# A change to a kernel

A Trainium2 kernel in raw Bass. Each change is traced through the code before it is run; then its result is given, and at the end why.

## The inputs

From the reference program:

~~~python
kernel_name = 'mk_macaron_d1_jaxref_r8_aea259'
_drawn_inputs = setup_inputs
def setup_inputs(seed: int=0):
    np.random.seed(seed)
    _w = jnp.asarray
    def _L0_attn_setup():
        import jax, jax.numpy as jnp
        import numpy as np
        NUM_HEADS = 16
        key = jax.random.key(seed)
        ks = jax.random.split(key, 11)
        B, S, D = (4, 128, 128)
        M = 128
        hd = D // NUM_HEADS
        s = 0.02
        return {'x': jax.random.normal(ks[0], (B, S, D), jnp.float32), 'Wq': jax.random.normal(ks[1], (D, D), jnp.float32) * s, 'bq': jax.random.normal(ks[2], (D,), jnp.float32) * s, 'Wk': jax.random.normal(ks[3], (D, D), jnp.float32) * s, 'bk': jax.random.normal(ks[4], (D,), jnp.float32) * s, 'Wv': jax.random.normal(ks[5], (D, D), jnp.float32) * s, 'bv': jax.random.normal(ks[6], (D,), jnp.float32) * s, 'Wo': jax.random.normal(ks[7], (D, D), jnp.float32) * s, 'bo': jax.random.normal(ks[8], (D,), jnp.float32) * s, 'rel_k': jax.random.normal(ks[9], (2 * M + 1, hd), jnp.float32), 'rel_v': jax.random.normal(ks[10], (2 * M + 1, hd), jnp.float32)}
    _L0_attn_in = _L0_attn_setup()
    def _L0_ffn_setup():
        import jax, jax.numpy as jnp
        import numpy as np
        HIDDEN = 128
        INTER = 512
        key = jax.random.key(seed)
        k1, k2, k3, k4, k5 = jax.random.split(key, 5)
        hidden_states = jax.random.normal(k1, (4, 256, HIDDEN), dtype=jnp.float32)
        W1 = jax.random.normal(k2, (HIDDEN, INTER), dtype=jnp.float32) * (1.0 / np.sqrt(HIDDEN))
        b1 = jax.random.normal(k3, (INTER,), dtype=jnp.float32) * 0.02
        W2 = jax.random.normal(k4, (INTER, HIDDEN), dtype=jnp.float32) * (1.0 / np.sqrt(INTER))
        b2 = jax.random.normal(k5, (HIDDEN,), dtype=jnp.float32) * 0.02
        return {'hidden_states': hidden_states, 'W1': W1, 'b1': b1, 'W2': W2, 'b2': b2}
    _L0_ffn_in = _L0_ffn_setup()
    _d = {'L0_attn_x': _L0_attn_in['x'], 'L0_attn_Wq': _L0_attn_in['Wq'], 'L0_attn_bq': _L0_attn_in['bq'], 'L0_attn_Wk': _L0_attn_in['Wk'], 'L0_attn_bk': _L0_attn_in['bk'], 'L0_attn_Wv': _L0_attn_in['Wv'], 'L0_attn_bv': _L0_attn_in['bv'], 'L0_attn_Wo': _L0_attn_in['Wo'], 'L0_attn_bo': _L0_attn_in['bo'], 'L0_attn_rel_k': _L0_attn_in['rel_k'], 'L0_attn_rel_v': _L0_attn_in['rel_v'], 'L0_ffn_W1': _L0_ffn_in['W1'], 'L0_ffn_b1': _L0_ffn_in['b1'], 'L0_ffn_W2': _L0_ffn_in['W2'], 'L0_ffn_b2': _L0_ffn_in['b2']}
    _x0 = _d['L0_attn_x']
    _d['L0_attn_x'] = jax.random.normal(jax.random.fold_in(jax.random.key(seed), 1), (8, 512, 128), dtype=_x0.dtype)
    del _x0
    return _d
def setup_inputs(seed=0):
    import zlib
    import numpy as np
    out = dict(_drawn_inputs(seed))
    spreads = {}
    factors = {'L0_attn_Wq': 6.465,
     'L0_attn_bq': 8.0,
     'L0_attn_Wk': 8.0,
     'L0_attn_bk': 8.0,
     'L0_attn_Wv': 7.096,
     'L0_attn_bv': 8.0,
     'L0_attn_bo': 3.181,
     'L0_attn_rel_k': 5.117,
     'L0_ffn_b1': 5.104,
     'L0_ffn_b2': 3.433}
    for name, (base, spread) in spreads.items():
        noise = np.random.default_rng([zlib.crc32(name.encode()), seed]).standard_normal(out[name].shape)
        drawn = base * np.exp(spread * noise) if base else spread * noise
        out[name] = jnp.asarray(drawn.astype(out[name].dtype))
    for name, factor in factors.items():
        out[name] = (out[name] * factor).astype(out[name].dtype)
    return out
~~~

## The kernel

This version passes the check below. Parts that the changes do not touch are left out, as marked.

~~~python
from contextlib import ExitStack
import numpy as np
import concourse.bass as bass
from concourse import mybir
F32 = mybir.dt.float32
BF16 = mybir.dt.bfloat16
ALU = mybir.AluOpType
ACT = mybir.ActivationFunctionType
AX = mybir.AxisListType
RMAX = bass.bass_isa.ReduceOp.max
P = 128
B, S, D = 8, 512, 128
H, HD = 16, 8
INTER = 512
REL = 128
NC = S // P
UQ = 32
UPG = P // UQ
UPB = S // UQ
COLS = H * UQ
EPS = 1e-5
SCALE = float(HD) ** -0.5
PAIRS = [(0, 0), (0, 1), (0, 2), (1, 0), (1, 1), (1, 2), (2, 0), (2, 1)]
NP = len(PAIRS)
Q_ROWS = [slice(0, 3), slice(3, 6), slice(6, 8)]
K_ROWS = [slice(0, 7, 3), slice(1, 8, 3), slice(2, 6, 3)]
HALF = NP * HD
TR0, TRW = 512, 1024
TV0 = 2 * P - 1
TVW = 3 * P
OCT = 8
NO = P // OCT
SUM_ROW = 3 * HD
def seat(h):
    return (h // 3, h % 3, 0) if h < 12 else (h - 12, 0, 1)
BY_QUADRANT = sorted(range(H), key=lambda h: (seat(h)[2], seat(h)[1], seat(h)[0]))
UP, DOWN = 1, 2
LAST_T = 3 * NC
KEYS, QUERIES, VALUES = LAST_T + 1, LAST_T + 2, LAST_T + 3
NSTAGE = LAST_T + 4
def by_act(k):
    return sum(1 for s in range(k + 1) if s <= LAST_T and s % 3 != DOWN or s in (KEYS, QUERIES))
ACT_STAGES = by_act(NSTAGE - 1)
def stages_at(t):
    if t % 2 == 0 and 2 <= t <= 2 * NC + 2:
        return [(3 * t // 2 - 3,), (3 * t // 2 - 2,), (3 * t // 2 - 1,)]
    return [(), (VALUES,) if t == VALUES_AT else (), ()]
NORMS = NC + 1
VALUES_AT = 2 * NC + 3
K_SLOT = 2 * NC + 3
Q_SLOT = 2 * NC + 3
QEO_SLOT = Q_SLOT + 2
V_RAW_SLOT = VALUES_AT + 1
V_SLOT = 3
TAIL = 10
def constants():
    p = np.arange(P)
    ident = np.eye(P, dtype=np.float32)
    sel = np.zeros((P, 3, 32), np.float32)
    for place in range(3):
        sel[p, place, HD * place + p % HD] = 1
    spread = np.zeros((P, 2, P), np.float32)
    for region in range(2):
        place = (p % 32) // HD if region == 0 else 0 * p
        spread[p - p % 32 + SUM_ROW + np.where(place < 3, place, 0), region, p] = 1
    own = np.zeros((P, 2, OCT), np.float32)
    own[p, p // 64, 7 - (p % 64) // 8] = 1
    part = np.zeros((P, 3), np.float32)
    part[p, [PAIRS[r % NP][1] for r in p]] = 1
    return np.ascontiguousarray(np.concatenate(
        [ident, spread.reshape(P, -1), sel.reshape(P, -1), own.reshape(P, -1), part], axis=1))
CW = constants().shape[1]
ZEROED = 7
def build(nc, x, wqT, wkT, wvT, woT, bq, bk, bv, bo, relkT, relv, w1, b1, w2, b2, cst, out):
    with ExitStack() as ctx:
        def sb(name, shape, dt=F32):
            return ctx.enter_context(nc.sbuf_tensor(name, shape, dt))
        def ps(name, shape):
            return ctx.enter_context(nc.psum_tensor(name, shape, F32))
        def sem(name):
            return ctx.enter_context(nc.semaphore(name))
        stack_k = nc.dram_tensor("stack_k", (2, H, HD, NP, S), BF16).ap()
        stack_q = nc.dram_tensor("stack_q", (2, H, HD, NP, S), BF16).ap()
        stack_qe = nc.dram_tensor("stack_qe", (2, H, HD, NP, S), BF16).ap()
        stack_qo = nc.dram_tensor("stack_qo", (2, H, HD, NP, S), BF16).ap()
        relv_ext = nc.dram_tensor("relv_ext", (2 * TV0 + 1, HD), F32).ap()
        w1_sb = sb("w1_sb", [P, INTER])
        w2_sb = sb("w2_sb", [P, NC, D])
        wq_sb, wk_sb, wv_sb = (sb(n, [P, D]) for n in ("wq_sb", "wk_sb", "wv_sb"))
        wo_sb = sb("wo_sb", [P, 2, D])
        b1_sb = sb("b1_sb", [P, NC])
        bq_sb, bk_sb = sb("bq_sb", [P, 1]), sb("bk_sb", [P, 1])
        bv_sb, bo_sb, b2_sb = sb("bv_sb", [P, D]), sb("bo_sb", [P, D]), sb("b2_sb", [P, D])
        b2_half = sb("b2_half", [P, D])
        relv_far = sb("relv_far", [P, 2, HD])
        cst_sb = sb("cst_sb", [P, CW])
        ident = cst_sb[:, 0:P]
        spread = cst_sb[:, P:3 * P].rearrange("p (a b) -> p a b", a=2)
        sel = cst_sb[:, 3 * P:3 * P + 96].rearrange("p (a b) -> p a b", a=3)
        own = cst_sb[:, 3 * P + 96:3 * P + 96 + 2 * OCT].rearrange("p (a b) -> p a b", a=2)
        part = cst_sb[:, 3 * P + 96 + 2 * OCT:CW]
        tr = sb("tr", [P, TRW], BF16)
        tv = sb("tv", [P, TVW * HD])
        x_in = sb("x_in", [P, NC, D])
# ... lines 105 to 119 left out
        qf, kf = sb("qf", [P, S]), sb("kf", [P, S])
        qp, kp = sb("qp", [P, 3, S], BF16), sb("kp", [P, 3, S], BF16)
# ... lines 122 to 129 left out
        mtmp = sb("mtmp", [P, 2, H, UQ])
        mx = [sb(f"mx{i}", [P, COLS]) for i in range(2)]
        mall = [sb(f"mall{i}", [P, COLS]) for i in range(2)]
        rown = sb("rown", [P, H, P])
        trf = rown[:, 0:TRW // P, :].rearrange("p a b -> p (a b)")
        trr = rown[:, TRW // P:2 * TRW // P, :].rearrange("p a b -> p (a b)")
        trp = mtmp[:, 0].rearrange("p h q -> p (h q)").bitcast(BF16)
        o_sb, rden, attT = (sb(n, [P, 2, P]) for n in ("o_sb", "rden", "attT"))
        ps_s = ps("ps_s", [P, NC * COLS])
        ps_r = ps("ps_r", [P, 512])
        ps_o = ps("ps_o", [P, 512])
        ps_a = ps("ps_a", [P, 512])
        ps_b = ps("ps_b", [P, 512])
        c_loaded = sem("c_loaded")
# ... lines 144 to 155 left out
        q_split, k_split = sem("q_split"), sem("k_split")
# ... lines 157 to 159 left out
        k_stored, q_stored = sem("k_stored"), sem("q_stored")
# ... lines 161 to 166 left out
        shifted = sem("shifted")
        exped = sem("exped")
        v_used = sem("v_used")
        rel_done = sem("rel_done")
        masked = sem("masked")
        o_done = sem("o_done")
        o_copied, spread_done = sem("o_copied"), sem("spread_done")
        wo_zeroed, ones_set = sem("wo_zeroed"), sem("ones_set")
        rden_made, att_made = sem("rden_made"), sem("att_made")
        post_mm = sem("post_mm")
        x2_made = sem("x2_made")
        xn3T_made, h3_made = sem("xn3T_made"), sem("h3_made")
        xf_made, fin_made = sem("xf_made"), sem("fin_made")
# ... lines 180 to 182 left out
        out_t = out.rearrange("b (t p) d -> b t p d", p=P)
        loads = [
            (w1_sb[:], w1), (w2_sb[:], w2.rearrange("(c p) d -> p c d", p=P)),
            (wq_sb[:], wqT), (wk_sb[:], wkT), (wv_sb[:], wvT),
            (b1_sb[:], b1), (bq_sb[:], bq), (bk_sb[:], bk),
            (bv_sb[:], bv), (bo_sb[:], bo), (b2_sb[:], b2), (cst_sb[:], cst),
        ]
        NEARW = 2 * REL + 1
# ... lines 191 to 193 left out
                loads.append((trf[HALF * n + NP * d:HALF * n + NP * (d + 1), j0:j0 + NEARW],
                              relkT[d:d + 1, :].to_broadcast([NP, NEARW])))
        far_rows = [relv[0:1, :], relv[2 * REL:2 * REL + 1, :]]
        N_LOADS = len(loads) + 3 + 8
        block = ctx.enter_context(nc.Block())
        def every_batch(e, body, tail):
            body(0, 0, True)
            with e.Fori(0, (B - 2) // 2) as n:
                body(2 * n + 1, 1, True)
                body(2 * n + 2, 0, True)
            body(B - 1, 1, False)
            tail(B - 1)
        def at_least(e, s, n):
            if not isinstance(n, int) or n > 0:
                e.wait_ge(s, n)
        def stands_alone(e):
            e.sem_inc(wait_held, 1)
        def live(G):
            return not isinstance(G, int) or 0 <= G < B * NC
        @block.sync
        def _(sp):
            sp.dma_start(x_in[:], x_t[0]).then_inc(x_loaded, 16)
            mid = TV0 - REL
            sp.dma_start(relv_ext[mid:mid + NEARW, :], relv).then_inc(ext_made, 16)
            sp.dma_start(relv_ext[0:mid, :], bass.AP(relv.tensor, 0, [[0, mid], [1, HD]])).then_inc(ext_made, 16)
            sp.dma_start(relv_ext[mid + NEARW:, :],
                         bass.AP(relv.tensor, 2 * REL * HD, [[0, mid], [1, HD]])).then_inc(ext_made, 16)
            for dst, src in loads:
                sp.dma_start(dst, src).then_inc(c_loaded, 16)
            sp.wait_ge(wo_zeroed, 1)
            for quad in range(4):
                sp.dma_start(wo_sb[32 * quad:32 * quad + SUM_ROW, 0, :],
                             woT[SUM_ROW * quad:SUM_ROW * (quad + 1), :]).then_inc(c_loaded, 16)
                sp.dma_start(wo_sb[32 * quad:32 * quad + HD, 1, :],
                             woT[4 * SUM_ROW + HD * quad:4 * SUM_ROW + HD * (quad + 1), :]).then_inc(c_loaded, 16)
            for n in range(2):
                sp.dma_start(relv_far[:, n, :],
                             bass.AP(relv.tensor, n * 2 * REL * HD, [[0, P], [1, HD]])).then_inc(c_loaded, 16)
            sp.wait_ge(ext_made, 48)
            sp.dma_start(tv[:], bass.AP(relv_ext.tensor, 0, [[HD, P], [1, TVW * HD]])).then_inc(c_loaded, 16)
            def store_stacks(b, par):
                at_least(sp, k_split, 4 * b + 4)
                for i, pairs in enumerate(K_ROWS):
                    sp.dma_start(stack_k[par].rearrange("h d c s -> (h d) c s")[:, pairs],
                                 kp[:, i:i + 1, :].to_broadcast([P, len(range(NP)[pairs]), S])).then_inc(k_stored, 16)
                at_least(sp, qeo_made, b + 1)
                for i, pairs in enumerate(Q_ROWS):
                    for dst, src in ((stack_q, qp), (stack_qe, qe), (stack_qo, qo)):
                        sp.dma_start(dst[par].rearrange("h d c s -> (h d) c s")[:, pairs],
                                     src[:, i:i + 1, :].to_broadcast([P, len(range(NP)[pairs]), S])
                                     ).then_inc(q_stored, 16)
                sp.wait_ge(k_stored, 48 * (b + 1))
                for hp in range(2):
                    sp.dma_start(k2[par][HALF * hp:HALF * hp + HALF],
                                 stack_k[par].rearrange("(a hp) d c s -> hp (d c) a s", hp=2)[hp]).then_inc(k_ready, 16)
                sp.wait_ge(q_stored, 144 * (b + 1))
            def load_queries(b, par, g):
                at_least(sp, scored, 4 * UPG * (NC * b + g - 1))
                q = slice(P * g, P * g + P)
                for hp in range(2):
                    rows = slice(HALF * hp, HALF * hp + HALF)
                    sp.dma_start(qh[rows, g % 2].rearrange("r (a hp) q -> r hp a q", hp=2)[:, hp],
                                 stack_q[par].rearrange("(a hp) d c s -> hp (d c) a s", hp=2)[hp][:, :, q]
                                 ).then_inc(q_ready[g % 2], 16)
                    sp.dma_start(qq[rows, g % 2],
                                 (stack_qe, stack_qo)[hp][par].rearrange("h d c s -> (d c) h s")[:, :, q]
                                 ).then_inc(q_ready[g % 2], 16)
            def store_out(b, back):
                G = NC * b - back
                if not live(G):
                    return
                at_least(sp, fin_made, G + 1)
                stands_alone(sp)
                bb, g = b - (back + NC - 1) // NC, (-back) % NC
                sp.dma_start(out_t[bb, g], out_sb[g % 2][:]).then_inc(out_stored[g % 2], 16)
# ... lines 269 to 272 left out
            def body(b, par, more):
                if more:
                    at_least(sp, x1_made, 2 * NC * (b + 1))
                    stands_alone(sp)
                    sp.dma_start(x_in[:], x_t[b + 1]).then_inc(x_loaded, 16)
                store_out(b, 3)
                load_queries(b, par, 2)
                store_out(b, 2)
                load_queries(b, par, 3)
                store_out(b, 1)
                if more:
                    store_stacks(b + 1, 1 - par)
                    load_queries(b + 1, 1 - par, 0)
                store_out(b, 0)
                if more:
                    load_queries(b + 1, 1 - par, 1)
            def tail(b):
                for back in (-1, -2, -3):
                    store_out(b, back)
                for i in range(2):
                    sp.wait_ge(out_stored[i], 16 * B * NC // 2)
            every_batch(sp, body, tail)
        @block.tensor
        def _(pe):
            def stage(b, k):
                n = NSTAGE * b + k
                m, part_k = divmod(k, 3)
                if k <= LAST_T and part_k == 0:
                    if m == 0:
                        at_least(pe, v_made, b)
                    else:
                        at_least(pe, xn_made[1], NC * b + m)
                    if m < NC:
                        at_least(pe, xn_made[0], NC * b + m + 1)
                else:
                    at_least(pe, pre_act, ACT_STAGES * b + by_act(k - 1))
                if k == VALUES:
                    for c in range(NC):
                        mm = pe.matmul(ps_a[:, P * c:P * c + P], xn2T[:, P * c:P * c + P], wv_sb[:],
                                       start=True, stop=True)
                elif k > LAST_T:
                    mm = pe.matmul(ps_a[:], (wk_sb if k == KEYS else wq_sb)[:], xn2T[:], start=True, stop=True)
                elif part_k == 0:
                    if m < NC:
                        mm = pe.transpose(ps_a[:, 0:P], xn1[:], ident)
                    if m > 0:
                        mm = pe.transpose(ps_a[:, P:2 * P], xn2[:], ident)
                elif part_k == UP:
                    for i in range(NC):
                        mm = pe.matmul(ps_a[:, P * i:P * i + P], w1_sb[:, P * i:P * i + P], xn1T[:],
                                       start=True, stop=True)
                else:
                    for i in range(NC):
                        mm = pe.matmul(ps_a[:, 0:D], hT[:, i, :], w2_sb[:, i, :], start=(i == 0), stop=(i == NC - 1))
                mm.then_inc(pre_mm, 1)
# ... lines 328 to 354 left out
            def values(b, g, G, half):
                if half == 0:
                    at_least(pe, exped, UPG * (G + 1))
                    at_least(pe, o_copied, G)
                if g == 0:
                    at_least(pe, v_laid, 8 * b + 4 * half + 4)
                for c in range(2 * half, 2 * half + 2):
                    v = v_far if abs(c - g) > 1 else v_pad
                    for n, h in enumerate(BY_QUADRANT):
                        quad, _, region = seat(h)
                        mm = pe.matmul(ps_o[32 * quad:32 * quad + 32, P * region:P * region + P], v[:, c, h, :],
                                       w[g % 2][:, c, h, :], start=(c == 0 and n < 4), stop=False,
                                       skip_group_check=True)
                if half == 1:
                    mm.then_inc(v_used, 1)
            def spread_sums(G):
                at_least(pe, o_copied, G + 1)
                at_least(pe, fin_made, G)
                for region in range(2):
                    mm = pe.matmul(ps_b[:, P * region:P * region + P], spread[:, region, :], o_sb[:, region, :],
                                   start=True, stop=True)
                mm.then_inc(spread_done, 1)
            def relative(g, G, half, ops=range(NO // 4)):
                at_least(pe, masked, 2 * G + half)
                at_least(pe, exped, UPG * G + 2 * (half + 1))
                for op in ops:
                    near = [c for c in range(NC) if abs(c - g) <= 1]
                    for c in near:
                        for jj in range(2):
                            oc = NO // 2 * half + 2 * op + jj
                            i0 = P * (c - g) - OCT * oc + TV0 - (OCT - 1)
                            mm = pe.matmul(ps_r[64 * jj:64 * jj + 64, P * op:P * op + P],
                                           tv[:, HD * i0:HD * (i0 + OCT)],
                                           w[g % 2][:, c, :, OCT * oc:OCT * oc + OCT],
                                           start=(c == near[0]), stop=(c == near[-1]))
                if ops[-1] == NO // 4 - 1:
                    mm.then_inc(rel_done, 1)
            def select(G):
                at_least(pe, masked, 2 * G + 2)
                for h in BY_QUADRANT:
                    quad, place, region = seat(h)
                    mm = pe.matmul(ps_o[32 * quad:32 * quad + 32, P * region:P * region + P], sel[:, place, :],
                                   rown[:, h, :], start=False, stop=(region == 1), skip_group_check=True)
                mm.then_inc(o_done, 1)
            def after(G, k):
                if k == 0:
                    at_least(pe, att_made, G + 1)
                    for region in range(2):
                        mm = pe.matmul(ps_b[:, 0:D], attT[:, region, :], wo_sb[:, region, :],
                                       start=(region == 0), stop=(region == 1))
                elif k == 1:
                    at_least(pe, xn_made[2], G + 1)
                    mm = pe.transpose(ps_b[:, 0:P], xn3[:], ident)
                elif k == 2:
                    at_least(pe, xn3T_made, G + 1)
                    for i in range(NC):
                        mm = pe.matmul(ps_b[:, P * i:P * i + P], w1_sb[:, P * i:P * i + P], xn3T[:],
                                       start=True, stop=True)
                else:
                    at_least(pe, h3_made, G + 1)
                    for i in range(NC):
                        mm = pe.matmul(ps_b[:, 0:D], h3T[:, i, :], w2_sb[:, i, :], start=(i == 0), stop=(i == NC - 1))
                mm.then_inc(post_mm, 1)
            def slot(b, par, t, more):
                g, j = divmod(t, UPG)
                G = NC * b + g
# ... lines 421 to 433 left out
                    if live(G - 2):
                        select(G - 2)
                elif j == 1:
                    if live(G - 2):
                        spread_sums(G - 2)
                    if live(G - 1):
                        relative(vg, G - 1, 0, range(2, NO // 4))
                        values(vb, vg, G - 1, 0)
                elif j == 2:
                    if live(G - 1):
                        values(vb, vg, G - 1, 1)
                    if live(G - 2):
                        after(G - 2, 0)
                else:
                    if live(G - 2):
                        after(G - 2, 1)
                    if live(G - 1):
                        relative(vg, G - 1, 1)
                    if live(G - 2):
                        after(G - 2, 2)
                for k in end:
                    stage(b + 1, k)
            pe.wait_ge(c_loaded, 16 * N_LOADS)
            for k in range(NSTAGE):
                stage(0, k)
            pe.wait_ge(tr_step, 11)
            def body(b, par, more):
                for t in range(UPB):
                    slot(b, par, t, more)
            def tail(b):
                for t in range(UPB, UPB + TAIL):
                    slot(b, 1, t, False)
            every_batch(pe, body, tail)
        @block.scalar
        def _(act):
            def stage(b, k):
                if by_act(k) == by_act(k - 1):
                    return
                at_least(act, pre_mm, NSTAGE * b + k + 1)
                m, part_k = divmod(k, 3)
                if k == KEYS:
                    at_least(act, k_split, 4 * b)
                    ins = act.activation(kf[:], ps_a[:], ACT.Identity, bias=bk_sb[:, 0:1])
                elif k == QUERIES:
                    at_least(act, q_split, 4 * b)
                    ins = act.activation(qf[:], ps_a[:], ACT.Identity, bias=bq_sb[:, 0:1])
                elif part_k == 0:
                    if m < NC:
                        ins = act.copy(xn1T[:], ps_a[:, 0:P])
                    if m > 0:
                        ins = act.copy(xn2T[:, P * (m - 1):P * m], ps_a[:, P:2 * P])
                else:
                    for i in range(NC):
                        ins = act.activation(hT[:, i, :], ps_a[:, P * i:P * i + P], ACT.Relu, bias=b1_sb[:, i:i + 1])
                ins.then_inc(pre_act, 1)
            def evacuate(b, t):
                g, j = divmod(t, UPG)
                u, G = UPB * b + t, NC * b + g
                if j == 0:
                    at_least(act, rel_done, 2 * G - 2)
                for pair in range(2):
                    at_least(act, scored, 4 * u + 2 * pair + 2)
                    dst = w[g % 2][:, 2 * pair:2 * pair + 2, :, UQ * j:UQ * j + UQ].rearrange("p c h q -> p (c h) q")
                    src = ps_s[:, 2 * COLS * pair:2 * COLS * (pair + 1)].rearrange("p (a q) -> p a q", q=UQ)
                    act.copy(dst, src).then_inc(evacuated, 1)
            def exponent(u, t):
                g, j = divmod(t % UPB, UPG)
                at_least(act, shifted, u + 1)
                v = w[g % 2][:, :, :, UQ * j:UQ * j + UQ].rearrange("p c h q -> p (c h) q")
                act.activation(v, v, ACT.Exp, scale=SCALE).then_inc(exped, 1)
            def even_odd(b):
                at_least(act, q_split, 4 * b + 4)
                at_least(act, q_stored, 144 * b)
                for i, dst in enumerate((qe, qo)):
                    ins = act.copy(dst[:].rearrange("p a (s two) -> p a s two", two=2)[:, :, :, i],
                                   qp[:].rearrange("p a (s two) -> p a s two", two=2)[:, :, :, i])
                ins.then_inc(qeo_made, 1)
            def slot(b, t, more):
                g, j = divmod(t, UPG)
                G = NC * b + g
# ... lines 514 to 541 left out
            def body(b, par, more):
                for t in range(UPB):
                    slot(b, t, more)
            def tail(b):
                for t in range(UPB, UPB + TAIL):
                    slot(b, t, False)
            every_batch(act, body, tail)
        @block.vector
        def _(dve):
            def statistics(i, n, src):
                dve.bn_stats(st[:, i, :], src).then_inc(stats[i], 1)
                at_least(dve, stats[i], 2 * n + 1)
                stands_alone(dve)
                dve.bn_aggr(mv[:, i, :], st[:, i, :]).then_inc(stats[i], 1)
            def normalise(i, src, dst):
                dve.tensor_scalar(dst, src, mv[:, i, 0:1], rstd[:, i:i + 1],
                                  ALU.subtract, ALU.mult).then_inc(xn_made[i], 1)
# ... lines 559 to 577 left out
            def norm_apply(b, par, m):
                at_least(dve, rstd_made[0], NORMS * b + m + 1)
                if m > 0:
                    normalise(1, x1[par][:, m - 1, :], xn2[:])
                if m < NC:
                    normalise(0, x_in[:, m, :], xn1[:])
            def stage(b, k):
                if k == QUERIES:
                    at_least(dve, pre_act, ACT_STAGES * b + by_act(k))
                    at_least(dve, q_stored, 144 * b)
                    dve.tensor_copy(qp[:, 0, :], qf[:]).then_inc(q_split, 1)
                    at_least(dve, q_split, 4 * b + 1)
                    dve.tensor_tensor(qf[:], qf[:], qp[:, 0, :], ALU.subtract).then_inc(q_split, 1)
                    at_least(dve, q_split, 4 * b + 2)
                    dve.tensor_copy(qp[:, 1, :], qf[:]).then_inc(q_split, 1)
                    at_least(dve, q_split, 4 * b + 3)
                    dve.tensor_tensor(qp[:, 2, :], qf[:], qp[:, 1, :], ALU.subtract).then_inc(q_split, 1)
                elif k == VALUES:
                    at_least(dve, pre_mm, NSTAGE * b + k + 1)
                    at_least(dve, v_laid, 8 * b)
                    dve.tensor_tensor(v_raw[:], ps_a[:].rearrange("p (c d) -> p c d", c=NC),
                                      bv_sb[:].unsqueeze(1).to_broadcast([P, NC, D]), ALU.add).then_inc(v_made, 1)
            def chunk_max(b, t):
                g, j = divmod(t, UPG)
                u = UPB * b + t
                at_least(dve, evacuated, 2 * u + 2)
                v = w[g % 2][:, :, :, UQ * j:UQ * j + UQ]
                at_least(dve, maxed, u)
                dve.tensor_tensor(mtmp[:].rearrange("p c h q -> p (c h) q"),
                                  v[:, 0:2].rearrange("p c h q -> p (c h) q"),
                                  v[:, 2:4].rearrange("p c h q -> p (c h) q"), ALU.max).then_inc(mtmp_made, 1)
                at_least(dve, mtmp_made, u + 1)
                dve.tensor_tensor(mx[t % 2][:], mtmp[:, 0].rearrange("p h q -> p (h q)"),
                                  mtmp[:, 1].rearrange("p h q -> p (h q)"), ALU.max).then_inc(maxed, 1)
            def shift(u, t):
                g, j = divmod(t % UPB, UPG)
                at_least(dve, max_known, u + 1)
                v = w[g % 2][:, :, :, UQ * j:UQ * j + UQ]
                m = mall[t % 2][:].rearrange("p (h q) -> p h q", h=H).unsqueeze(1).to_broadcast([P, NC, H, UQ])
                dve.tensor_tensor(v, v, m, ALU.subtract).then_inc(shifted, 1)
            def mask(G, half):
                at_least(dve, rel_done, 2 * G + half + 1)
                if half == 0:
                    at_least(dve, o_done, G)
                r = ps_r[:].rearrange("p (o h q) -> p h o q", h=H, q=OCT)
                for jj in range(2):
                    dst = rown[:, :, 64 * half:64 * half + 64].rearrange("p h (o j q) -> p h o j q", j=2, q=OCT)[:, :, :, jj]
                    m = own[:, jj, :].unsqueeze(1).unsqueeze(1).to_broadcast([P, H, 4, OCT])
                    ins = dve.tensor_tensor(dst, r, m, ALU.mult)
                ins.then_inc(masked, 1)
            def attention(G):
                at_least(dve, spread_done, G + 1)
                dve.reciprocal(rden[:].rearrange("p r q -> p (r q)"), ps_b[:, 0:2 * P]).then_inc(rden_made, 1)
                at_least(dve, rden_made, G + 1)
                dve.tensor_tensor(attT[:], o_sb[:], rden[:], ALU.mult).then_inc(att_made, 1)
            def residual(G, g, par):
                at_least(dve, post_mm, 4 * G + 1)
                dve.tensor_tensor(xa[:], ps_b[:, 0:D], bo_sb[:], ALU.add).then_inc(x2_made, 1)
                at_least(dve, x2_made, 2 * G + 1)
                dve.tensor_tensor(x2[g % 2][:], xa[:], x1[par][:, g, :], ALU.add).then_inc(x2_made, 1)
                at_least(dve, x2_made, 2 * G + 2)
                statistics(2, G, x2[g % 2][:])
                at_least(dve, stats[2], 2 * G + 2)
                dve.tensor_scalar(var[:, 2:3], mv[:, 2, 1:2], EPS, None, ALU.add).then_inc(var_made[1], 1)
            def finish(G, g, b_last):
                at_least(dve, post_mm, 4 * G + 4)
                dve.scalar_tensor_tensor(out=xf[:], in0=ps_b[:, 0:D], scalar=0.5, in1=x2[g % 2][:],
                                         op0=ALU.mult, op1=ALU.add).then_inc(xf_made, 1)
                at_least(dve, xf_made, G + 1)
                at_least(dve, out_stored[g % 2], 16 * (2 * b_last + g // 2))
                dve.tensor_tensor(out_sb[g % 2][:], xf[:], b2_half[:], ALU.add).then_inc(fin_made, 1)
            def slot(b, par, t, more):
                g, j = divmod(t, UPG)
                G = NC * b + g
                def back(n):
                    q, place = divmod(g - n, NC)
                    return place, (par + q) % 2, b + q
# ... lines 655 to 679 left out
                    chunk_max(b, t)
                if t <= UPB and not (isinstance(b, int) and UPB * b + t == 0):
                    shift(UPB * b + t - 1, t - 1)
            dve.memset(wo_sb[:], 0.0).then_inc(wo_zeroed, 1)
            dve.memset(qe[:], 0.0).then_inc(zeroed, 1)
            dve.memset(qo[:], 0.0).then_inc(zeroed, 1)
            dve.memset(mv[:], 1.0).then_inc(zeroed, 1)
            dve.wait_ge(c_loaded, 16 * N_LOADS)
            dve.tensor_scalar(b2_half[:], b2_sb[:], 0.5, None, ALU.mult).then_inc(half_made, 1)
            dve.wait_ge(zeroed, ZEROED)
            for m in range(NORMS):
# ... lines 691 to 716 left out
            def body(b, par, more):
                for t in range(UPB):
                    slot(b, par, t, more)
            def tail(b):
                for t in range(UPB, UPB + TAIL):
                    slot(b, 1, t, False)
            every_batch(dve, body, tail)
        @block.gpsimd
        def _(pool):
            def split_keys(b, part):
                if part == 0:
                    at_least(pool, pre_act, ACT_STAGES * b + by_act(KEYS))
                    at_least(pool, k_stored, 48 * b)
                    stands_alone(pool)
                    pool.tensor_copy(kp[:, 0, :], kf[:]).then_inc(k_split, 1)
                    at_least(pool, k_split, 4 * b + 1)
                    pool.tensor_tensor(kf[:], kf[:], kp[:, 0, :], ALU.subtract).then_inc(k_split, 1)
                else:
                    at_least(pool, k_split, 4 * b + 2)
                    stands_alone(pool)
                    pool.tensor_copy(kp[:, 1, :], kf[:]).then_inc(k_split, 1)
                    at_least(pool, k_split, 4 * b + 3)
                    pool.tensor_tensor(kp[:, 2, :], kf[:], kp[:, 1, :], ALU.subtract).then_inc(k_split, 1)
            def sum_values(b, n):
                at_least(pool, v_made, b + 1)
                src = v_raw[:, 2 * n:2 * n + 2, :].rearrange("p c (h d) -> p (c h) d", d=HD)
                dst = v_sum[:, 2 * n:2 * n + 2, :].rearrange("p c (h d) -> p (c h) d", d=HD)
                far = relv_far[:, n, :].unsqueeze(1).to_broadcast([P, 2 * H, HD])
                pool.tensor_tensor(dst, src, far, ALU.add).then_inc(v_sums, 1)
            def lay_values(b, n):
                src, dst = ((v_raw, v_pad), (v_sum, v_far))[n]
                at_least(pool, v_used, NC * b)
                at_least(pool, v_sums, 2 * b + 2)
                stands_alone(pool)
                for place in range(4):
                    lo, hi, step = (place, 12, 3) if place < 3 else (12, H, 1)
                    c0 = HD * (place % 3)
                    pool.tensor_copy(
                        dst[:, :, lo:hi:step, c0:c0 + HD],
                        src[:].rearrange("p c (h d) -> p c h d", d=HD)[:, :, lo:hi:step, :]).then_inc(v_laid, 1)
            def root(i, n):
                cols = (slice(0, 2), slice(2, 3))[i]
                at_least(pool, var_made[i], n + 1)
                pool.tensor_tensor(rstd[:, cols], var[:, cols], minus_half[:, 0:2 - i], ALU.pow).then_inc(rstd_made[i], 1)
            def slot(b, t, more):
                u = UPB * b + t
                g, j = divmod(t, UPG)
                G = NC * b + g
# ... lines 765 to 797 left out
            def body(b, par, more):
                for t in range(UPB):
                    slot(b, t, more)
            def tail(b):
                for t in range(UPB, UPB + TAIL):
                    slot(b, t, False)
            every_batch(pool, body, tail)
def kernel(**inputs):
# ... lines 806 to 808 left out
    def rows(v):
        return np.broadcast_to(v, (P, v.shape[0]))
# ... lines 811 to 821 left out
    args = [nc.dram_tensor(k, v.shape, mybir.dt.from_np(v.dtype), kind="ExternalInput").ap()
            for k, v in arrays.items()]
    out = nc.dram_tensor("out", (B, S, D), F32, kind="ExternalOutput").ap()
# ... lines 825 to 828 left out
~~~

## The check

Each version is built for the chip and then run in the instruction-level simulator with its race detector on. The run must end, and the outputs must be finite and agree with the reference within bounds. A version can fail by a data race, a semaphore race, a deadlock, NaN or inf, wrong values, a read of memory that it has not written, or a refusal by the build. The simulator fills memory that was never written with NaN and refuses most reads of bytes that still belong to an earlier tile.

## Change 1, to the kernel above

~~~diff
--- before.py
+++ after.py
@@ -49,7 +49,7 @@
 VALUES_AT = 2 * NC + 3
 K_SLOT = 2 * NC + 3
 Q_SLOT = 2 * NC + 3
-QEO_SLOT = Q_SLOT + 2
+QEO_SLOT = Q_SLOT + 1
 V_RAW_SLOT = VALUES_AT + 1
 V_SLOT = 3
 TAIL = 10
@@ -60,15 +60,18 @@
     for place in range(3):
         sel[p, place, HD * place + p % HD] = 1
     spread = np.zeros((P, 2, P), np.float32)
-    for region in range(2):
-        place = (p % 32) // HD if region == 0 else 0 * p
-        spread[p - p % 32 + SUM_ROW + np.where(place < 3, place, 0), region, p] = 1
-    own = np.zeros((P, 2, OCT), np.float32)
-    own[p, p // 64, 7 - (p % 64) // 8] = 1
+    gather = np.zeros((P, 2, P), np.float32)
+    for h in range(H):
+        quad, place, region = seat(h)
+        for d in range(HD):
+            spread[32 * quad + SUM_ROW + place, region, HD * h + d] = 1
+            gather[32 * quad + HD * place + d, region, HD * h + d] = 1
+    own = np.zeros((P, OCT), np.float32)
+    own[p, 7 - (p % 64) // 8] = 1
     part = np.zeros((P, 3), np.float32)
     part[p, [PAIRS[r % NP][1] for r in p]] = 1
     return np.ascontiguousarray(np.concatenate(
-        [ident, spread.reshape(P, -1), sel.reshape(P, -1), own.reshape(P, -1), part], axis=1))
+        [ident, spread.reshape(P, -1), gather.reshape(P, -1), sel.reshape(P, -1), own, part], axis=1))
 CW = constants().shape[1]
 ZEROED = 7
 def build(nc, x, wqT, wkT, wvT, woT, bq, bk, bv, bo, relkT, relv, w1, b1, w2, b2, cst, out):
@@ -86,8 +89,7 @@
         relv_ext = nc.dram_tensor("relv_ext", (2 * TV0 + 1, HD), F32).ap()
         w1_sb = sb("w1_sb", [P, INTER])
         w2_sb = sb("w2_sb", [P, NC, D])
-        wq_sb, wk_sb, wv_sb = (sb(n, [P, D]) for n in ("wq_sb", "wk_sb", "wv_sb"))
-        wo_sb = sb("wo_sb", [P, 2, D])
+        wq_sb, wk_sb, wv_sb, wo_sb = (sb(n, [P, D]) for n in ("wq_sb", "wk_sb", "wv_sb", "wo_sb"))
         b1_sb = sb("b1_sb", [P, NC])
         bq_sb, bk_sb = sb("bq_sb", [P, 1]), sb("bk_sb", [P, 1])
         bv_sb, bo_sb, b2_sb = sb("bv_sb", [P, D]), sb("bo_sb", [P, D]), sb("b2_sb", [P, D])
@@ -96,9 +98,10 @@
         cst_sb = sb("cst_sb", [P, CW])
         ident = cst_sb[:, 0:P]
         spread = cst_sb[:, P:3 * P].rearrange("p (a b) -> p a b", a=2)
-        sel = cst_sb[:, 3 * P:3 * P + 96].rearrange("p (a b) -> p a b", a=3)
-        own = cst_sb[:, 3 * P + 96:3 * P + 96 + 2 * OCT].rearrange("p (a b) -> p a b", a=2)
-        part = cst_sb[:, 3 * P + 96 + 2 * OCT:CW]
+        gather = cst_sb[:, 3 * P:5 * P].rearrange("p (a b) -> p a b", a=2)
+        sel = cst_sb[:, 5 * P:5 * P + 96].rearrange("p (a b) -> p a b", a=3)
+        own = cst_sb[:, 5 * P + 96:5 * P + 96 + OCT]
+        part = cst_sb[:, 5 * P + 96 + OCT:CW]
         tr = sb("tr", [P, TRW], BF16)
         tv = sb("tv", [P, TVW * HD])
         x_in = sb("x_in", [P, NC, D])
@@ -130,11 +133,12 @@
         mtmp = sb("mtmp", [P, 2, H, UQ])
         mx = [sb(f"mx{i}", [P, COLS]) for i in range(2)]
         mall = [sb(f"mall{i}", [P, COLS]) for i in range(2)]
-        rown = sb("rown", [P, H, P])
-        trf = rown[:, 0:TRW // P, :].rearrange("p a b -> p (a b)")
-        trr = rown[:, TRW // P:2 * TRW // P, :].rearrange("p a b -> p (a b)")
-        trp = mtmp[:, 0].rearrange("p h q -> p (h q)").bitcast(BF16)
-        o_sb, rden, attT = (sb(n, [P, 2, P]) for n in ("o_sb", "rden", "attT"))
+        rown = sb("rown", [P, H, NO // 2, OCT])
+        trf = w[1][:, 0, 0:H // 2, :].rearrange("p a b -> p (a b)")
+        trr = w[1][:, 0, H // 2:H, :].rearrange("p a b -> p (a b)")
+        trp = w[1][:, 1, 0:H // 4, :].rearrange("p a b -> p (a b)").bitcast(BF16)
+        o_sb = sb("o_sb", [P, 2, P])
+        rden, attT = sb("rden", [P, P]), sb("attT", [P, P])
         ps_s = ps("ps_s", [P, NC * COLS])
         ps_r = ps("ps_r", [P, 512])
         ps_o = ps("ps_o", [P, 512])
@@ -167,11 +171,12 @@
         shifted = sem("shifted")
         exped = sem("exped")
         v_used = sem("v_used")
+        even_selected = sem("even_selected")
         rel_done = sem("rel_done")
         masked = sem("masked")
         o_done = sem("o_done")
-        o_copied, spread_done = sem("o_copied"), sem("spread_done")
-        wo_zeroed, ones_set = sem("wo_zeroed"), sem("ones_set")
+        o_copied, compacted = sem("o_copied"), sem("compacted")
+        ones_set = sem("ones_set")
         rden_made, att_made = sem("rden_made"), sem("att_made")
         post_mm = sem("post_mm")
         x2_made = sem("x2_made")
@@ -183,7 +188,7 @@
         out_t = out.rearrange("b (t p) d -> b t p d", p=P)
         loads = [
             (w1_sb[:], w1), (w2_sb[:], w2.rearrange("(c p) d -> p c d", p=P)),
-            (wq_sb[:], wqT), (wk_sb[:], wkT), (wv_sb[:], wvT),
+            (wq_sb[:], wqT), (wk_sb[:], wkT), (wv_sb[:], wvT), (wo_sb[:], woT),
             (b1_sb[:], b1), (bq_sb[:], bq), (bk_sb[:], bk),
             (bv_sb[:], bv), (bo_sb[:], bo), (b2_sb[:], b2), (cst_sb[:], cst),
         ]
@@ -194,7 +199,7 @@
                 loads.append((trf[HALF * n + NP * d:HALF * n + NP * (d + 1), j0:j0 + NEARW],
                               relkT[d:d + 1, :].to_broadcast([NP, NEARW])))
         far_rows = [relv[0:1, :], relv[2 * REL:2 * REL + 1, :]]
-        N_LOADS = len(loads) + 3 + 8
+        N_LOADS = len(loads) + 3
         block = ctx.enter_context(nc.Block())
         def every_batch(e, body, tail):
             body(0, 0, True)
@@ -220,19 +225,13 @@
                          bass.AP(relv.tensor, 2 * REL * HD, [[0, mid], [1, HD]])).then_inc(ext_made, 16)
             for dst, src in loads:
                 sp.dma_start(dst, src).then_inc(c_loaded, 16)
-            sp.wait_ge(wo_zeroed, 1)
-            for quad in range(4):
-                sp.dma_start(wo_sb[32 * quad:32 * quad + SUM_ROW, 0, :],
-                             woT[SUM_ROW * quad:SUM_ROW * (quad + 1), :]).then_inc(c_loaded, 16)
-                sp.dma_start(wo_sb[32 * quad:32 * quad + HD, 1, :],
-                             woT[4 * SUM_ROW + HD * quad:4 * SUM_ROW + HD * (quad + 1), :]).then_inc(c_loaded, 16)
             for n in range(2):
                 sp.dma_start(relv_far[:, n, :],
                              bass.AP(relv.tensor, n * 2 * REL * HD, [[0, P], [1, HD]])).then_inc(c_loaded, 16)
             sp.wait_ge(ext_made, 48)
             sp.dma_start(tv[:], bass.AP(relv_ext.tensor, 0, [[HD, P], [1, TVW * HD]])).then_inc(c_loaded, 16)
             def store_stacks(b, par):
-                at_least(sp, k_split, 4 * b + 4)
+                at_least(sp, k_split, 3 * b + 3)
                 for i, pairs in enumerate(K_ROWS):
                     sp.dma_start(stack_k[par].rearrange("h d c s -> (h d) c s")[:, pairs],
                                  kp[:, i:i + 1, :].to_broadcast([P, len(range(NP)[pairs]), S])).then_inc(k_stored, 16)
@@ -367,13 +366,14 @@
                                        skip_group_check=True)
                 if half == 1:
                     mm.then_inc(v_used, 1)
-            def spread_sums(G):
+            def compact(G):
                 at_least(pe, o_copied, G + 1)
-                at_least(pe, fin_made, G)
-                for region in range(2):
-                    mm = pe.matmul(ps_b[:, P * region:P * region + P], spread[:, region, :], o_sb[:, region, :],
-                                   start=True, stop=True)
-                mm.then_inc(spread_done, 1)
+                at_least(pe, xf_made, G)
+                for n, rows in enumerate((spread, gather)):
+                    for region in range(2):
+                        mm = pe.matmul(ps_b[:, P * n:P * n + P], rows[:, region, :], o_sb[:, region, :],
+                                       start=(region == 0), stop=(region == 1))
+                mm.then_inc(compacted, 1)
             def relative(g, G, half, ops=range(NO // 4)):
                 at_least(pe, masked, 2 * G + half)
                 at_least(pe, exped, UPG * G + 2 * (half + 1))
@@ -391,17 +391,24 @@
                     mm.then_inc(rel_done, 1)
             def select(G):
                 at_least(pe, masked, 2 * G + 2)
-                for h in BY_QUADRANT:
-                    quad, place, region = seat(h)
-                    mm = pe.matmul(ps_o[32 * quad:32 * quad + 32, P * region:P * region + P], sel[:, place, :],
-                                   rown[:, h, :], start=False, stop=(region == 1), skip_group_check=True)
+                stands_alone(pe)
+                for jj in range(2):
+                    rows = slice(64 * jj, 64 * jj + 64)
+                    for h in BY_QUADRANT:
+                        quad, place, region = seat(h)
+                        cols = ps_o[32 * quad:32 * quad + 32, P * region:P * region + P]
+                        mm = pe.matmul(cols.rearrange("r (o j q) -> r j o q", j=2, q=OCT)[:, jj],
+                                       sel[rows, place, :], rown[rows, h], start=False,
+                                       stop=(region == 1), skip_group_check=True)
+                    if jj == 0:
+                        mm.then_inc(even_selected, 1)
+                        at_least(pe, even_selected, G + 1)
+                        stands_alone(pe)
                 mm.then_inc(o_done, 1)
             def after(G, k):
                 if k == 0:
                     at_least(pe, att_made, G + 1)
-                    for region in range(2):
-                        mm = pe.matmul(ps_b[:, 0:D], attT[:, region, :], wo_sb[:, region, :],
-                                       start=(region == 0), stop=(region == 1))
+                    mm = pe.matmul(ps_b[:, 0:D], attT[:], wo_sb[:], start=True, stop=True)
                 elif k == 1:
                     at_least(pe, xn_made[2], G + 1)
                     mm = pe.transpose(ps_b[:, 0:P], xn3[:], ident)
@@ -434,10 +441,11 @@
                     if live(G - 2):
                         select(G - 2)
                 elif j == 1:
-                    if live(G - 2):
-                        spread_sums(G - 2)
                     if live(G - 1):
                         relative(vg, G - 1, 0, range(2, NO // 4))
+                    if live(G - 2):
+                        compact(G - 2)
+                    if live(G - 1):
                         values(vb, vg, G - 1, 0)
                 elif j == 2:
                     if live(G - 1):
@@ -445,10 +453,12 @@
                     if live(G - 2):
                         after(G - 2, 0)
                 else:
+                    if live(G - 1):
+                        relative(vg, G - 1, 1, range(0, 2))
                     if live(G - 2):
                         after(G - 2, 1)
                     if live(G - 1):
-                        relative(vg, G - 1, 1)
+                        relative(vg, G - 1, 1, range(2, NO // 4))
                     if live(G - 2):
                         after(G - 2, 2)
                 for k in end:
@@ -472,11 +482,15 @@
                 at_least(act, pre_mm, NSTAGE * b + k + 1)
                 m, part_k = divmod(k, 3)
                 if k == KEYS:
-                    at_least(act, k_split, 4 * b)
-                    ins = act.activation(kf[:], ps_a[:], ACT.Identity, bias=bk_sb[:, 0:1])
+                    at_least(act, k_split, 3 * b)
+                    at_least(act, k_stored, 48 * b)
+                    act.activation(kf[:], ps_a[:], ACT.Identity, bias=bk_sb[:, 0:1])
+                    ins = act.activation(kp[:, 0, :], ps_a[:], ACT.Identity, bias=bk_sb[:, 0:1])
                 elif k == QUERIES:
-                    at_least(act, q_split, 4 * b)
-                    ins = act.activation(qf[:], ps_a[:], ACT.Identity, bias=bq_sb[:, 0:1])
+                    at_least(act, q_split, 3 * b)
+                    at_least(act, q_stored, 144 * b)
+                    act.activation(qf[:], ps_a[:], ACT.Identity, bias=bq_sb[:, 0:1])
+                    ins = act.activation(qp[:, 0, :], ps_a[:], ACT.Identity, bias=bq_sb[:, 0:1])
                 elif part_k == 0:
                     if m < NC:
                         ins = act.copy(xn1T[:], ps_a[:, 0:P])
@@ -502,7 +516,7 @@
                 v = w[g % 2][:, :, :, UQ * j:UQ * j + UQ].rearrange("p c h q -> p (c h) q")
                 act.activation(v, v, ACT.Exp, scale=SCALE).then_inc(exped, 1)
             def even_odd(b):
-                at_least(act, q_split, 4 * b + 4)
+                at_least(act, q_split, 3 * b + 3)
                 at_least(act, q_stored, 144 * b)
                 for i, dst in enumerate((qe, qo)):
                     ins = act.copy(dst[:].rearrange("p a (s two) -> p a s two", two=2)[:, :, :, i],
@@ -584,13 +598,10 @@
             def stage(b, k):
                 if k == QUERIES:
                     at_least(dve, pre_act, ACT_STAGES * b + by_act(k))
-                    at_least(dve, q_stored, 144 * b)
-                    dve.tensor_copy(qp[:, 0, :], qf[:]).then_inc(q_split, 1)
-                    at_least(dve, q_split, 4 * b + 1)
                     dve.tensor_tensor(qf[:], qf[:], qp[:, 0, :], ALU.subtract).then_inc(q_split, 1)
-                    at_least(dve, q_split, 4 * b + 2)
+                    at_least(dve, q_split, 3 * b + 1)
                     dve.tensor_copy(qp[:, 1, :], qf[:]).then_inc(q_split, 1)
-                    at_least(dve, q_split, 4 * b + 3)
+                    at_least(dve, q_split, 3 * b + 2)
                     dve.tensor_tensor(qp[:, 2, :], qf[:], qp[:, 1, :], ALU.subtract).then_inc(q_split, 1)
                 elif k == VALUES:
                     at_least(dve, pre_mm, NSTAGE * b + k + 1)
@@ -620,16 +631,14 @@
                 if half == 0:
                     at_least(dve, o_done, G)
                 r = ps_r[:].rearrange("p (o h q) -> p h o q", h=H, q=OCT)
-                for jj in range(2):
-                    dst = rown[:, :, 64 * half:64 * half + 64].rearrange("p h (o j q) -> p h o j q", j=2, q=OCT)[:, :, :, jj]
-                    m = own[:, jj, :].unsqueeze(1).unsqueeze(1).to_broadcast([P, H, 4, OCT])
-                    ins = dve.tensor_tensor(dst, r, m, ALU.mult)
-                ins.then_inc(masked, 1)
+                dve.tensor_tensor(rown[:, :, 4 * half:4 * half + 4, :], r,
+                                  own.unsqueeze(1).unsqueeze(1).to_broadcast([P, H, 4, OCT]),
+                                  ALU.mult).then_inc(masked, 1)
             def attention(G):
-                at_least(dve, spread_done, G + 1)
-                dve.reciprocal(rden[:].rearrange("p r q -> p (r q)"), ps_b[:, 0:2 * P]).then_inc(rden_made, 1)
+                at_least(dve, compacted, G + 1)
+                dve.reciprocal(rden[:], ps_b[:, 0:P]).then_inc(rden_made, 1)
                 at_least(dve, rden_made, G + 1)
-                dve.tensor_tensor(attT[:], o_sb[:], rden[:], ALU.mult).then_inc(att_made, 1)
+                dve.tensor_tensor(attT[:], ps_b[:, P:2 * P], rden[:], ALU.mult).then_inc(att_made, 1)
             def residual(G, g, par):
                 at_least(dve, post_mm, 4 * G + 1)
                 dve.tensor_tensor(xa[:], ps_b[:, 0:D], bo_sb[:], ALU.add).then_inc(x2_made, 1)
@@ -680,7 +689,6 @@
                     chunk_max(b, t)
                 if t <= UPB and not (isinstance(b, int) and UPB * b + t == 0):
                     shift(UPB * b + t - 1, t - 1)
-            dve.memset(wo_sb[:], 0.0).then_inc(wo_zeroed, 1)
             dve.memset(qe[:], 0.0).then_inc(zeroed, 1)
             dve.memset(qo[:], 0.0).then_inc(zeroed, 1)
             dve.memset(mv[:], 1.0).then_inc(zeroed, 1)
@@ -726,16 +734,12 @@
             def split_keys(b, part):
                 if part == 0:
                     at_least(pool, pre_act, ACT_STAGES * b + by_act(KEYS))
-                    at_least(pool, k_stored, 48 * b)
-                    stands_alone(pool)
-                    pool.tensor_copy(kp[:, 0, :], kf[:]).then_inc(k_split, 1)
-                    at_least(pool, k_split, 4 * b + 1)
                     pool.tensor_tensor(kf[:], kf[:], kp[:, 0, :], ALU.subtract).then_inc(k_split, 1)
-                else:
-                    at_least(pool, k_split, 4 * b + 2)
+                    at_least(pool, k_split, 3 * b + 1)
                     stands_alone(pool)
                     pool.tensor_copy(kp[:, 1, :], kf[:]).then_inc(k_split, 1)
-                    at_least(pool, k_split, 4 * b + 3)
+                else:
+                    at_least(pool, k_split, 3 * b + 2)
                     pool.tensor_tensor(kp[:, 2, :], kf[:], kp[:, 1, :], ALU.subtract).then_inc(k_split, 1)
             def sum_values(b, n):
                 at_least(pool, v_made, b + 1)
~~~

### Trace

1. The hunks, in order.
- `QEO_SLOT` goes from 13 to 12.
- `constants()`: `spread` is rebuilt head by head, `gather` is new, and `own` shrinks to `[P, OCT]`. The slices of `cst_sb` follow.
- `wo_sb` becomes `[P, D]` and joins `loads`. The eight quadrant loads, the memset and `wo_zeroed` go.
- `rown` becomes `[P, 16, 8, 8]`. `trf`, `trr` and `trp` move from `rown` and `mtmp` to `w[1]`. `rden` and `attT` become `[P, P]`.
- Semaphores: `even_selected` is added, and `compacted` replaces `spread_done`.
- PE: `compact`, `select` in two row halves, one matmul in `after(G, 0)`, and a new order of calls in `slot`.
- ACT writes `kp[:, 0]` and `qp[:, 0]`. The split counts fall from 4 to 3 per batch.
- DVE and Pool: the first copies are gone, `mask` is one instruction, and `attention` reads both operands' sources from `ps_b`.

2. Constants. Widths are 128 + 256 + 256 + 96 + 8 + 3. The slices are 0:128, 128:384, 384:640, 640:736, 736:744 and 744:CW, so they match. For h = 5, `seat` gives quad 1, place 2, region 0. `spread` sets row 32+24+2 = 58 and `gather` sets rows 48 to 55, both to columns 40 to 47. For h = 13, quad 1, region 1: row 56 and rows 32 to 39, columns 104 to 111. The old `spread` used row 58 for partitions 48 to 55 and row 56 in region 1, so the sum rows agree. All 128 columns get exactly one sum, so the reciprocal meets no zero from an uncovered column.

3. Is `wo_sb` in matching row order? The old load put `woT` row 24*quad + 8*place + d at row 32*quad + 8*place + d. For region 0 that is row 8h + d; for region 1 it is 96 + 8*quad + d = 8h + d. `gather` produces rows 8h + d, and the plain load of `woT` has that order. `N_LOADS = len(loads) + 3` counts the added entry, two `relv_far` loads and one `tv` load. The removed `wo_zeroed` wait protected only the removed loads over a memset.

4. Setup scratch in `w[1]`. `trf` and `trr` are 8*128 = 1024 columns each, and `trp` is 4*128 fp32 words = 1024 bf16, given fp32 `w`, whose declaration is left out. The three areas are disjoint. Can the first true writer of `w[1]` overtake the setup? `evacuate` at t = 4 waits for `scored`, whose matmuls follow `pe.wait_ge(tr_step, 11)`. The setup steps themselves are left out. The earlier alias to `mtmp` needed the same order already at t = 0, while `w[1]` is first overwritten four slots later.

5. `mask`. `ps_r` holds op 0..3, then h, then q; its view is `[P, 16, 4, 8]`, as are `rown[:, :, 4*half:4*half+4, :]` and the broadcast of `own`. One operand is PSUM, the others SBUF. Halves 0 and 1 fill octet pairs 0..3 and 4..7, so every byte of `rown` is written before `select`. Reuse is closed by `at_least(dve, o_done, G)`: `o_done` rides on the last matmul of the second half, and the skill's TensorE page has matmuls completing in program order.

6. `select` indices. Partitions 0..63 carry octet oc = 8*half + 2*op, partitions 64..127 carry oc + 1. Pair o = 4*half + op goes to query 16*o + 8*jj + q. The output view `(o j q) -> j o q` at `jj` is `[32, 8, 8]` with exactly that address. The moving operand is `[64, 8, 8]` and the stationary `[64, 32]`, both starting at partition 0 or 64. For jj = 1, o = 7, q = 7 the column is 127, the last. The old version added zeros from the other 64 partitions, so the sum is unchanged.

7. Row tiles in one bank. The two halves are different row tiles writing `ps_o`. The Trainium skill's PSUM page says different row tiles may not write one bank at the same time and that software must order them. The first half ends with `mm.then_inc(even_selected, 1)`, followed by `at_least(pe, even_selected, G + 1)`. For G = 0, 15, 31 the waits are 1, 16, 32, one increment each. What of neighbours? Earlier `values` matmuls precede `rel_done`, which precedes `masked` 2G+2, for which `select` waits. The next `values` waits for `o_copied`, which follows `o_done`. The matmuls between write `ps_r`, `ps_b`, `ps_s` or `ps_a`. No overlap remains.

8. Accumulate bits. `values` clears each quadrant of `ps_o` with its first four matmuls, then sets columns 0..255 of every quadrant. Both halves of `select` use `start=False` and therefore add.

9. `compact`. Columns 0:128 get the sums and 128:256 the attention rows; each is a region 0 / region 1 group. The second group's start clears bits but no data, and the first group is finished by then. `xf_made >= G` comes from the instruction that read `ps_b` in `finish(G - 1)`, so the weaker wait still covers the bank's last reader. `attention` reads one PSUM operand per instruction, and `att_made` follows both reads, which protects `ps_b` against `after(G, 0)`. `compacted` follows the PE's earlier reading of `attT`. The writer of `o_sb` is left out.

10. The new PE order. At j = 1, `relative` waits for `masked` 2(G-1), which `select(G-2)` already demanded, and older `exped` values. At j = 3, `relative(vg, G-1, 1, range(0, 2))` now stands before `after(G-2, 1)`. It needs `masked` 2(G-1)+1 and `exped` 4G. Does either require the transpose behind it? The transpose feeds the later `xn3T` chain on ACT. For G = 5 the exponent needed is that of unit 19, while PE is in slot 23. The slot code of ACT is left out. DVE's mask of half 0 needs `rel_done` from slot j = 1 and `o_done` from slot j = 0. No printed line makes a cycle. `ops[-1]` is 1, then 3, so `rel_done` rises once per half.

11. Key split. ACT waits `k_split >= 3b` and `k_stored >= 48b`, writes `kf`, then `kp[:, 0]`, and increments `pre_act` on the second. ScalarE's queue is strict FIFO. Both read `ps_a`, which PE reuses only after `pre_act`. Pool counts 3b+1, 3b+2, 3b+3, and `store_stacks` waits 3b+3. With b = 0, 3, 7 the ends are 3, 12, 24. Pool's dropped `k_stored` wait comes through `pre_act`.

12. Query split. ACT waits `q_stored >= 144b` before replacing `qp[:, 0]`; the old `even_odd` read is earlier on ACT and also covered by those stores. DVE inherits that order by `pre_act`, counts to 3b+3, and `even_odd` waits for 3b+3. The stores of batch b precede the stage for b+1's data and depend on nothing later, so the wait ends. Values are the same bf16 rounding of the same biased result.

13. `QEO_SLOT` = 12 puts `even_odd` one slot after the query split at 11. It still waits for the count, and DVE's slot 11 needs nothing visible from ACT's slot 12; the calls themselves are left out.

14. Space shrinks: `rown` loses 4 KiB, `rden` and `attT` 512 bytes each, `wo_sb` 512, against 992 more in `cst_sb`.

15. Weighing. No certain fault was found. The remaining risks are the unseen slot order on ACT and DVE, and the builder's view of a 64-row by 32-column tile, on which the skill gives only the 32-aligned rule. The riskiest new access is the second row half of `select` into `ps_o`, closed by `at_least(pe, even_selected, G + 1)`. The forecast is a pass.

Verdict before the run: it passes the check (chance of passing: 80 in 100).

### Result

The version passed the check.

## Why change 1 passed

A near version failed with a data race:

~~~text
PsumBankConflict: PSUM bank conflict (core 0): PE WRITE(ps_o) and the earlier PE WRITE(ps_o) both use PSUM bank 5, partitions 0-31, and nothing orders them: the earlier instruction is PE instruction #871 and engine PE is only synchronized with PE instructions through #761. PSUM collision: two Tensor Engine matmuls from different row tiles (stationary operands at SBUF partitions 0 and 64, tiling mode 64x32) write the same PSUM bank quadrant (partitions 0-31 and 0-31) without ordering. The PE array runs different row tiles of one tiling mode concurrently; on trn2 this is NRT error 1004 (PSUM_COLLISION) at 4 or more fp32 columns per matmul and silently wrong sums at 1-2 columns.
[cut]
~~~

From that version to this one:

~~~diff
--- before.py
+++ after.py
@@ -172,4 +172,5 @@
         exped = sem("exped")
         v_used = sem("v_used")
+        even_selected = sem("even_selected")
         rel_done = sem("rel_done")
         masked = sem("masked")
@@ -400,4 +401,8 @@
                                        sel[rows, place, :], rown[rows, h], start=False,
                                        stop=(region == 1), skip_group_check=True)
+                    if jj == 0:
+                        mm.then_inc(even_selected, 1)
+                        at_least(pe, even_selected, G + 1)
+                        stands_alone(pe)
                 mm.then_inc(o_done, 1)
             def after(G, k):
~~~

`select` now contracts 64 rows at a time: `sel[rows, place, :]` and `rown[rows, h]` start at partition 0 for `jj == 0` and at partition 64 for `jj == 1`. Both halves write `ps_o`, with the same four 32-partition quadrants. They write different columns, but that does not separate them. The deciding rule is in the Trainium skill's PSUM page: different row tiles may not write the same bank and quadrant at once, and software must order them.

The order comes from `mm.then_inc(even_selected, 1)` on the last even matmul, then `at_least(pe, even_selected, G + 1)` before the first odd one. The semaphore rises once per `G`, so the counts meet.

The near version differs only in lacking this semaphore and these lines. Its message names two writes of `ps_o` in bank 5, partitions 0-31, with stationary operands at SBUF partitions 0 and 64, in mode 64x32. The earlier of the two writes is PE instruction #871, and PE was synchronized with its own instructions only through #761. The pair is likely an even and an odd matmul of one `select`, since only those operands are cut at 64 rows onto `ps_o`.

The kernel before the change used all 128 rows in each `select` matmul, so no two row tiles met there. Neither version was run on a chip. The message gives error 1004 for this collision at four or more fp32 columns; each matmul here writes 64.

The trace in hindsight. The forecast was right. Step 7 decided it: it found the two row tiles on `ps_o`, cited the rule and closed it with the `even_selected` wait, recounted as 1, 16 and 32 for `G` = 0, 15 and 31. The near run confirms that this wait is needed. Steps 4, 10, 12 and 13 rested partly on left-out setup steps, slot code or call sites, and step 9 on the unseen writer of `o_sb`; step 4 also assumed fp32 `w`. The pass settles, for the simulator, the doubts about slot order and about the builder accepting a 64-row by 32-column tile. It settles nothing about the chip.

To carry over. When a full-height matmul is split into row halves that write one PSUM bank and quadrant, check for a completion wait on PE between the last matmul of one half and the first of the other, even where their columns are disjoint.
